# A change to a kernel

A Trainium2 kernel in Tile for eight cores. Each change is traced through the code before it is run; then its result is given, and at the end why.

## The inputs

From the reference program:

~~~python
kernel_name = 'mk_seq_preln_d1_jaxref_r8_d7b363'
_drawn_inputs = setup_float32
def setup_float32(seed: int=0):
    np.random.seed(seed)
    _w = jnp.asarray
    def _L0_attn_setup():
        import jax, jax.numpy as jnp
        import numpy as np
        NUM_HEADS = 16
        DIM = 128
        key = jax.random.key(0)
        kx, kwq, kbq, kwk, kbk = jax.random.split(key, 5)
        B, N, C = (2, 256, DIM)
        s = 1.0 / np.sqrt(C)
        return {'x': jax.random.normal(kx, (B, N, C), dtype=jnp.float32), 'Wq': jax.random.normal(kwq, (C, C), dtype=jnp.float32) * s, 'bq': jax.random.normal(kbq, (C,), dtype=jnp.float32) * 0.01, 'Wk': jax.random.normal(kwk, (C, C), dtype=jnp.float32) * s, 'bk': jax.random.normal(kbk, (C,), dtype=jnp.float32) * 0.01}
    _L0_attn_in = _L0_attn_setup()
    def _L0_ffn_setup():
        import jax, jax.numpy as jnp
        import numpy as np
        D_MODEL = 128
        N_EXPERTS = 8
        TOP_K = 2
        FFN_HIDDEN = 4 * D_MODEL
        key = jax.random.key(0)
        ks = jax.random.split(key, 6)
        def xavier(k, shape):
            fan_in, fan_out = (shape[-2], shape[-1])
            lim = jnp.sqrt(6.0 / (fan_in + fan_out))
            return jax.random.uniform(k, shape, jnp.float32, -lim, lim)
        x = jax.random.normal(ks[0], (4, 256, D_MODEL), jnp.float32)
        w_gate = xavier(ks[1], (N_EXPERTS, D_MODEL))
        W1 = xavier(ks[2], (N_EXPERTS, D_MODEL, FFN_HIDDEN))
        b1 = jnp.zeros((N_EXPERTS, FFN_HIDDEN), jnp.float32)
        W2 = xavier(ks[3], (N_EXPERTS, FFN_HIDDEN, D_MODEL))
        b2 = jnp.zeros((N_EXPERTS, D_MODEL), jnp.float32)
        return {'x': x, 'w_gate': w_gate, 'W1': W1, 'b1': b1, 'W2': W2, 'b2': b2}
    _L0_ffn_in = _L0_ffn_setup()
    _d = {'L0_attn_x': _L0_attn_in['x'], 'L0_attn_Wq': _L0_attn_in['Wq'], 'L0_attn_bq': _L0_attn_in['bq'], 'L0_attn_Wk': _L0_attn_in['Wk'], 'L0_attn_bk': _L0_attn_in['bk'], 'L0_ffn_w_gate': _L0_ffn_in['w_gate'], 'L0_ffn_W1': _L0_ffn_in['W1'], 'L0_ffn_b1': _L0_ffn_in['b1'], 'L0_ffn_W2': _L0_ffn_in['W2'], 'L0_ffn_b2': _L0_ffn_in['b2']}
    _x0 = _d['L0_attn_x']
    _d['L0_attn_x'] = jax.random.normal(jax.random.fold_in(jax.random.key(0), 1), (4, 512, 128), dtype=_x0.dtype)
    del _x0
    return _d
def setup_float32(seed=0):
    import zlib
    import numpy as np
    out = dict(_drawn_inputs(seed))
    spreads = {'L0_ffn_b1': (0.0, 0.1), 'L0_ffn_b2': (0.0, 0.1)}
    factors = {'L0_attn_bq': 37.686, 'L0_attn_bk': 3.684}
    for name, (base, spread) in spreads.items():
        noise = np.random.default_rng([zlib.crc32(name.encode()), seed]).standard_normal(out[name].shape)
        drawn = base * np.exp(spread * noise) if base else spread * noise
        out[name] = jnp.asarray(drawn.astype(out[name].dtype))
    for name, factor in factors.items():
        out[name] = (out[name] * factor).astype(out[name].dtype)
    return out
def setup_inputs():
    return {k: jnp.asarray(v).astype(jnp.bfloat16) for k, v in setup_float32(0).items()}
~~~

## The kernel

This version passes the check below.

~~~python
import numpy as np
import ml_dtypes
from concourse import mybir, bass
AF = mybir.ActivationFunctionType
ALU = mybir.AluOpType
AX = mybir.AxisListType
ET = mybir.EngineType
BF = mybir.dt.bfloat16
F32 = mybir.dt.float32
SCALE = 128.0 ** -0.5
EPS = 1e-5
def input_shard_spec():
    return {"L0_attn_x": (("core_a", "core_b"), None, None)}
def kernel(tc, ins, outs):
    nc = tc.nc
    out = outs[0]
    with (
        tc.sbuf_pool(name="cst", bufs=1) as cst,
        tc.sbuf_pool(name="wk", bufs=2) as wk,
        tc.sbuf_pool(name="wkp", bufs=3) as wkp,
        tc.psum_pool(name="ps_s", bufs=2) as ps_s,
        tc.psum_pool(name="ps_a", bufs=2) as ps_a,
        tc.psum_pool(name="ps_m", bufs=2) as ps_m,
    ):
        everyA = cst.tile([128, 8, 128], BF, name="everyA")
        everyB = cst.tile([128, 8, 128], BF, name="everyB")
        mineA = cst.tile([128, 128], BF, name="mineA")
        mineB = cst.tile([128, 128], BF, name="mineB")
        with tc.manual_schedule(engines={ET.PE, ET.Activation, ET.DVE, ET.Pool, ET.SP}):
            dsrc = cst.tile([128, 128], BF, name="dsrc")
            nc.vector.memset(dsrc[:], 1.0)
            ones = dsrc
            epst = cst.tile([128, 1], F32, name="epst")
            nc.vector.memset(epst[:], EPS)
            mhalf = cst.tile([128, 1], F32, name="mhalf")
            nc.vector.memset(mhalf[:], -0.5)
            brow = cst.tile([128, 2, 128], BF, name="brow")
            nc.vector.memset(brow[:], 0.0)
            bqm = cst.tile([128, 544], BF, name="bqm")
            nc.vector.memset(bqm[:], 0.0)
            wqm = cst.tile([128, 544], BF, name="wqm")
            nc.vector.memset(wqm[:], 0.0)
            half = nc.vector.snap(nc.vector.partition_id() % 2)
            x_sb = cst.tile([128, 2, 2, 128], BF, name="x_sb")
            nc.sync.dma_start(out=x_sb[:], in_=ins["L0_attn_x"][0].rearrange("(h p t) d -> p h t d", h=2, t=2))
            wkq = cst.tile([128, 2, 128], BF, name="wkq")
            c_dr = nc.inline_tensor(np.eye(128, dtype=np.float32).astype(ml_dtypes.bfloat16), name="c_ident")
            ident = cst.tile([128, 128], BF, name="ident")
            nc.sync.dma_start(out=ident[:], in_=c_dr[:, :])
            bkr = brow[:, 0, :]
            nc.sync.dma_start(out=brow[0:1, 1, :], in_=ins["L0_attn_bq"][:].unsqueeze(0))
            nc.sync.dma_start(out=brow[0:1, 0, :], in_=ins["L0_attn_bk"][:].unsqueeze(0))
            nc.sync.dma_start(out=wkq[:, 1, :], in_=ins["L0_attn_Wq"][:, :])
            nc.scalar.preload_act_table_set("natural_log_exp_and_others")
            nc.sync.dma_start(out=wkq[:, 0, :], in_=ins["L0_attn_Wk"][:, :])
            wg = cst.tile([8, 128], BF, name="wg")
            nc.sync.dma_start(out=wg[:], in_=ins["L0_ffn_w_gate"][:, :])
            b2t = cst.tile([8, 128], BF, name="b2t")
            nc.sync.dma_start(out=b2t[:], in_=ins["L0_ffn_b2"][:, :])
            b1r = cst.tile([64, 128], BF, name="b1r")
            for r in range(2):
                nc.sync.dma_start(out=b1r[32 * r:32 * r + 32, :], in_=ins["L0_ffn_b1"].rearrange("e (c p) -> (e c) p", c=4))
            w1 = cst.tile([128, 8, 512], BF, name="w1")
            nc.sync.dma_start(out=w1[:], in_=ins["L0_ffn_W1"].rearrange("e d h -> d e h"))
            w2 = cst.tile([128, 8, 4, 128], BF, name="w2")
            nc.sync.dma_start(out=w2[:], in_=ins["L0_ffn_W2"].rearrange("e (c p) d -> p e c d", c=4))
            kT = cst.tile([128, 4, 128], BF, name="kT")
            vaug = cst.tile([128, 4, 16, 10], BF, name="vaug")
            qm = cst.tile([128, 2, 4, 128], BF, name="qm")
            xown = cst.tile([128, 2, 128], BF, name="xown")
            def diag(a):
                return a.rearrange("p (j s) -> p j s", s=136)[:, :, 0:128].rearrange("p j (g c) -> p j g c", c=32)[:, :, :, 0:8]
            nc.gpsimd.memset(vaug[:, :, :, 8:10], 1.0)
            nc.gpsimd.tensor_copy(diag(bqm[0:1, :]), brow[0:1, 1, :].rearrange("p (g j d) -> p j g d", g=4, j=4))
            nc.gpsimd.tensor_copy(diag(wqm[:]), wkq[:, 1, :].rearrange("p (g j d) -> p j g d", g=4, j=4))
            def xs_v(i):
                return x_sb[:, bass.ds(half if i < 2 else 1 - half, 1), i % 2, :].squeeze(1)
            def dummy(o, n, start=False):
                while n > 0:
                    m = min(n, 512)
                    w = o.shape[-1]
                    m = min(m, w)
                    if m > 128:
                        m -= m % 128
                        nc.tensor.matmul(o[:, 0:m], lhsT=dsrc[:], rhs=dsrc[:].unsqueeze(1).to_broadcast([128, m // 128, 128]),
                                         start=start, stop=True, skip_group_check=True)
                    else:
                        nc.tensor.matmul(o[:, 0:m], lhsT=dsrc[:], rhs=dsrc[:, 0:m], start=start, stop=True, skip_group_check=True)
                    n -= m
            def dummy_ct(o, n):
                for cg in range(4):
                    nc.tensor.matmul(o[32 * cg:32 * cg + 32, 0:n], lhsT=dsrc[:, 0:32],
                                     rhs=dsrc[:, 0:64].unsqueeze(1).to_broadcast([128, n // 64, 64]), start=True, stop=True, skip_group_check=True)
            st = cst.tile([128, 4, 6], F32, name="st")
            mv = cst.tile([128, 4, 2], F32, name="mv")
            lg = cst.tile([128, 4], F32, name="lg")
            rs = cst.tile([128, 4], F32, name="rs")
            xn = cst.tile([128, 4, 128], BF, name="xn")
            xnT = cst.tile([128, 4, 128], BF, name="xnT")
            wup = ps_s.tile([128, 1024], F32, name="s")
            dummy(wup[:, 0:512], 3200, True)
            nc.vector.bn_stats(st[:, 0, :], xs_v(0))
            nc.vector.bn_stats(st[:, 1, :], xs_v(1))
            nc.vector.bn_aggr(mv[:, 0, :], st[:, 0, :])
            nc.scalar.activation(lg[:, 0:1], mv[:, 0, 1:2], AF.Ln, bias=epst[:])
            nc.scalar.activation(rs[:, 0:1], lg[:, 0:1], AF.Exp, scale=-0.5)
            nc.vector.bn_stats(st[:, 2, :], xs_v(2))
            nc.vector.bn_stats(st[:, 3, :], xs_v(3))
            for i in range(1, 4):
                nc.vector.bn_aggr(mv[:, i, :], st[:, i, :])
            nc.scalar.activation(lg[:, 1:4], mv[:, 1:4, 1], AF.Ln, bias=epst[:])
            nc.scalar.activation(rs[:, 1:4], lg[:, 1:4], AF.Exp, scale=-0.5)
            def norm(i):
                nc.vector.tensor_scalar(xn[:, i, :], xs_v(i), mv[:, i, 0:1], rs[:, i:i + 1], op0=ALU.subtract, op1=ALU.mult)
            norm(0)
            def q_proj(pq, j, js, t):
                nc.tensor.matmul(pq[:, j, :], lhsT=wqm[:, 128 * js:128 * js + 128], rhs=xnT[:, t, :],
                                 start=False, stop=True, skip_group_check=True)
            def q_bias(pq, j, js):
                nc.tensor.matmul(pq[:, j, :], lhsT=bqm[:, 128 * js:128 * js + 128], rhs=ones[:],
                                 start=(j == 0), stop=False, skip_group_check=True)
            pq = [ps_a.tile([128, 2, 128], F32, name="acc") for _ in range(2)]
            for b in range(2):
                for j in range(2):
                    q_bias(pq[b], j, 2 * b + j)
            pk = ps_m.tile([128, 2, 128], F32, name="m")
            nc.tensor.matmul(pk[:, 0, :], lhsT=bkr, rhs=ones[:], start=True, stop=False, skip_group_check=True)
            dummy(wup[:, 0:512], 128, True)
            pt0 = ps_m.tile([128, 128], BF, name="m")
            nc.tensor.transpose(pt0[:], xn[:, 0, :], ident[:])
            nc.vector.tensor_copy(xnT[:, 0, :], pt0[:])
            dummy(wup[:, 0:512], 384, True)
            nc.tensor.matmul(pk[:, 0, :], lhsT=wkq[:, 0, :], rhs=xnT[:, 0, :], start=False, stop=True, skip_group_check=True)
            for b in range(2):
                for j in range(2):
                    q_proj(pq[b], j, 2 * b + j, 0)
            norm(1)
            nc.scalar.activation(kT[:, 0, :], pk[:, 0, :], AF.Copy)
            nc.vector.tensor_copy(qm[:, 0, 0:2, :], pq[0][:])
            nc.scalar.activation(qm[:, 0, 2:4, :], pq[1][:], AF.Copy)
            def tile_T(i, n):
                pt = ps_m.tile([128, n, 128], BF, name="m")
                for k in range(n):
                    nc.tensor.transpose(pt[:, k, :], xn[:, i + k, :], ident[:])
                nc.vector.tensor_copy(xnT[:, i:i + n, :], pt[:])
            def tile_K(i, n):
                p = ps_m.tile([128, n, 128], F32, name="m")
                pf = p[:].rearrange("p a b -> p (a b)")
                nc.tensor.matmul(p[:], lhsT=bkr, rhs=ones[:].unsqueeze(1).to_broadcast([128, n, 128]), start=True, stop=False, skip_group_check=True)
                nc.tensor.matmul(pf, lhsT=wkq[:, 0, :], rhs=xnT[:, i:i + n, :].rearrange("p a b -> p (a b)"), start=False, stop=True, skip_group_check=True)
                nc.vector.tensor_copy(kT[:, i:i + n, :], p[:])
            def tile_V(i):
                p = ps_m.tile([128, 128], F32, name="m")
                nc.tensor.matmul(p[:], lhsT=ones[:], rhs=bkr, start=True, stop=False, skip_group_check=True)
                nc.tensor.matmul(p[:], lhsT=xnT[:, i, :], rhs=wkq[:, 0, :], start=False, stop=True, skip_group_check=True)
                nc.vector.tensor_copy(vaug[:, i, :, 0:8], p[:].rearrange("p (h d) -> p h d", d=8))
            def q_B(half_):
                p = ps_m.tile([128, 2, 128], F32, name="m")
                for j in range(2):
                    q_bias(p, j, 2 * half_ + j)
                for j in range(2):
                    q_proj(p, j, 2 * half_ + j, 1)
                nc.vector.tensor_copy(qm[:, 1, 2 * half_:2 * half_ + 2, :], p[:])
            tri = cst.tile([128, 8, 8], F32, name="tri")
            en = cst.tile([128, 8], F32, name="en")
            b1T = cst.tile([128, 32], F32, name="b1T")
            wgT = cst.tile([128, 8], BF, name="wgT")
            def late_const():
                nc.gpsimd.memset(tri[:], 0.0)
                for e in range(1, 8):
                    nc.gpsimd.memset(tri[:, e, 0:e], 1.0)
                nc.gpsimd.memset(en[:], float(np.exp(1.0)))
                pt = ps_m.tile([128, 8], BF, name="m")
                nc.tensor.transpose(pt[:], wg[:], ident[0:8, 0:8])
                nc.vector.tensor_copy(wgT[:], pt[:])
            def late_const2():
                pb = ps_m.tile([128, 32], BF, name="m")
                nc.tensor.transpose(pb[:], b1r[0:32, :], ident[0:32, 0:32])
                nc.vector.tensor_copy(b1T[:], pb[:])
                nc.vector.tensor_copy(xown[:, 0, :], xs_v(0))
                nc.vector.tensor_copy(xown[:, 1, :], xs_v(1))
            batches = [(t, kc, gp) for t in range(2) for kc in range(4) for gp in range(2)]
            DUMMY = {0: 256, 1: 256, 2: 256, 5: 448, 6: 448, 7: 192, 8: 192, 9: 448, 10: 448, 11: 384}
            stiles, ptiles, av, avd = {}, {}, {}, {}
            def emit_S(i):
                t, kc, gp = batches[i]
                s = ps_s.tile([128, 2, 4, 128], F32, name="s")
                for g2 in range(2):
                    g = 2 * gp + g2
                    nc.tensor.matmul(s[:, g2, :, :], lhsT=kT[32 * g:32 * g + 32, kc, :], rhs=qm[32 * g:32 * g + 32, t, :, :],
                                     start=True, stop=True, skip_group_check=True)
                stiles[i] = s
            def emit_exp(i):
                s = stiles[i]
                p = wkp.tile([128, 8, 128], BF, name="p")
                nc.scalar.activation(p[:], s[:].rearrange("p a b c -> p (a b) c"), AF.Exp, scale=SCALE)
                ptiles[i] = p
            xy = [None, None]
            def av_init(f):
                xy[f] = ps_a.tile([128, 2, 2, 128], F32, name="acc")
                nc.vector.memset(xy[f][:], 0.0)
            def emit_AV(i):
                t, kc, gp = batches[i]
                p = ptiles[i]
                for hh in range(8):
                    cg, j = hh % 4, hh // 4
                    nc.tensor.matmul(xy[gp][32 * cg:32 * cg + 9, t, j, :], lhsT=vaug[:, kc, 8 * gp + 4 * j + cg, 0:9], rhs=p[:, hh, :],
                                     start=False, stop=(kc == 3), skip_group_check=True)
            R = {}
            avs, avt = {}, {}
            def av_copy(t, f):
                if f == 0:
                    avs[t] = wk.tile([128, 4, 128], BF, name="avs")
                nc.vector.tensor_copy(avs[t][:, 2 * f:2 * f + 2, :], xy[f][:, t])
            def av_T(t, f):
                avt[t, f] = ps_m.tile([128, 2, 128], BF, name="m")
                for j in range(2):
                    nc.tensor.transpose(avt[t, f][:, j, :], avs[t][:, 2 * f + j, :], ident[:])
            def resid(t, f):
                if f == 0:
                    R[t] = {"x2": wk.tile([128, 128], F32, name="x2")}
                src = avt[t, f][:].rearrange("p j (g c) -> p j g c", c=32)
                rc = wk.tile([128, 2, 4], F32, name="rc")
                nc.vector.reciprocal(rc[:], src[:, :, :, 8])
                x2 = R[t]["x2"][:, 64 * f:64 * f + 64]
                nc.vector.tensor_tensor(out=x2.rearrange("p (j g c) -> p j g c", j=2, g=4), in0=src[:, :, :, 0:8],
                                        in1=rc[:].unsqueeze(3).to_broadcast([128, 2, 4, 8]), op=ALU.mult)
                nc.vector.tensor_tensor(out=x2, in0=x2, in1=xown[:, t, 64 * f:64 * f + 64], op=ALU.add)
            def ln2_a(t):
                r = R[t]
                st2 = wk.tile([128, 6], F32, name="st2")
                mv2 = wk.tile([128, 2], F32, name="mv2")
                nc.vector.bn_stats(st2[:], r["x2"][:])
                nc.vector.bn_aggr(mv2[:], st2[:])
                rs2 = wk.tile([128, 1], F32, name="rs2")
                ve2 = wk.tile([128, 1], F32, name="ve2")
                nc.vector.tensor_scalar(ve2[:], mv2[:, 1:2], EPS, None, op0=ALU.add)
                nc.gpsimd.tensor_tensor(out=rs2[:], in0=ve2[:], in1=mhalf[:], op=ALU.pow)
                r["mv"], r["rs"] = mv2, rs2
            def ln2_b(t):
                r = R[t]
                xn2 = wk.tile([128, 128], BF, name="xn2")
                nc.vector.tensor_scalar(xn2[:], r["x2"][:], r["mv"][:, 0:1], r["rs"][:], op0=ALU.subtract, op1=ALU.mult)
                r["xn"] = xn2
            def xT(t):
                r = R[t]
                p = ps_m.tile([128, 128], BF, name="m")
                nc.tensor.transpose(p[:], r["xn"][:], ident[:])
                r["xT"] = wk.tile([128, 128], BF, name="xn2T")
                nc.vector.tensor_copy(r["xT"][:], p[:])
            def gate_lg(t):
                r = R[t]
                lgp = ps_m.tile([128, 8], F32, name="m")
                nc.tensor.matmul(lgp[:], lhsT=r["xT"][:], rhs=wgT[:], start=True, stop=True, skip_group_check=True)
                lg2 = wk.tile([128, 8], F32, name="lg2")
                nc.vector.tensor_copy(lg2[:], lgp[:])
                mx = wk.tile([128, 1], F32, name="mx")
                nc.vector.reduce_max(mx[:], lg2[:], axis=AX.X)
                ls = wk.tile([128, 8], F32, name="ls")
                nc.vector.tensor_scalar(ls[:], lg2[:], mx[:], None, op0=ALU.subtract)
                ex = wk.tile([128, 8], F32, name="ex")
                nc.gpsimd.tensor_tensor(out=ex[:], in0=en[:], in1=ls[:], op=ALU.pow)
                r["lg"], r["ex"] = lg2, ex
            def gate_rank(t):
                r = R[t]
                e = nc.gpsimd if t == 0 else nc.vector
                lj = r["lg"][:].unsqueeze(1).to_broadcast([128, 8, 8])
                le = r["lg"][:].unsqueeze(2).to_broadcast([128, 8, 8])
                gt = wk.tile([128, 8, 8], F32, name="gt")
                nc.vector.tensor_tensor(out=gt[:], in0=lj, in1=le, op=ALU.is_gt)
                eq = wk.tile([128, 8, 8], F32, name="eq")
                nc.vector.tensor_tensor(out=eq[:], in0=lj, in1=le, op=ALU.is_equal)
                e.tensor_tensor(out=eq[:], in0=eq[:], in1=tri[:], op=ALU.mult)
                e.tensor_tensor(out=gt[:], in0=gt[:], in1=eq[:], op=ALU.add)
                r["gt"] = gt
            def gate_w(t):
                r = R[t]
                rk = wk.tile([128, 8], F32, name="rk")
                nc.vector.reduce_sum(rk[:], r["gt"][:], axis=AX.X)
                r["rk"] = rk
                sm = wk.tile([128, 1], F32, name="sm")
                nc.vector.reduce_sum(sm[:], r["ex"][:], axis=AX.X)
                rsm = wk.tile([128, 1], F32, name="rsm")
                nc.vector.reciprocal(rsm[:], sm[:])
                cw = wk.tile([128, 8], F32, name="cw")
                nc.vector.tensor_scalar(cw[:], r["rk"][:], 1.5, rsm[:], op0=ALU.is_lt, op1=ALU.mult)
                nc.vector.tensor_tensor(out=cw[:], in0=cw[:], in1=r["ex"][:], op=ALU.mult)
                cwb = wk.tile([128, 8], BF, name="cwb")
                nc.vector.tensor_copy(cwb[:], cw[:])
                r["cw"], r["cwb"] = cw, cwb
            def gate_b2a(t):
                r = R[t]
                pc = ps_m.tile([8, 128], BF, name="m")
                nc.tensor.transpose(pc[:], r["cwb"][:], ident[:])
                r["cwT"] = wk.tile([8, 128], BF, name="cwT")
                nc.vector.tensor_copy(r["cwT"][:], pc[:])
            def gate_b2b(t):
                r = R[t]
                r["pb"] = ps_m.tile([128, 128], F32, name="m")
                nc.tensor.matmul(r["pb"][:], lhsT=r["cwT"][:], rhs=b2t[:], start=True, stop=True, skip_group_check=True)
            def comb_b2(t):
                nacc = wk.tile([128, 128], F32, name="accs")
                nc.vector.tensor_tensor(out=nacc[:], in0=acc[t], in1=R[t]["pb"][:], op=ALU.add)
                acc[t] = nacc[:]
            def w1_bias(h, e, r):
                nc.tensor.matmul(h, lhsT=b1r[32 * r:32 * r + 32, :],
                                 rhs=ident[32 * r:32 * r + 32, 32 * r + 4 * e:32 * r + 4 * e + 4].unsqueeze(2).to_broadcast([32, 4, 128]),
                                 start=True, stop=False, skip_group_check=True)
            def w1_main(h, e, x2T, first=False):
                for c in range(4):
                    nc.tensor.matmul(h[:, c, :], lhsT=w1[:, e, 128 * c:128 * c + 128], rhs=x2T[:],
                                     start=(first and c == 0), stop=True, skip_group_check=True)
            hA = cst.tile([128, 8, 4, 128], BF, name="hA")
            preh = {}
            def preA(e):
                preA_pe(e)
                preA_dve(e)
            def preA_pe(e):
                h = ps_m.tile([128, 4, 128], F32, name="m")
                w1_main(h, e, R[0]["xT"], True)
                preh[e] = h
            def preA_dve(e):
                h = preh[e]
                nc.vector.tensor_tensor(out=hA[:, e, :, :], in0=h[:], in1=b1T[:, 4 * e:4 * e + 4].unsqueeze(2).to_broadcast([128, 4, 128]), op=ALU.add)
            hB = {}
            def w1_psum(t, q):
                h = ps_s.tile([128, 2, 4, 128], F32, name="s")
                for e2 in range(2):
                    w1_bias(h[:, e2], 2 * q + e2, e2)
                hB[t, q] = h
            def w1_go(t, q):
                for e2 in range(2):
                    w1_main(hB[t, q][:, e2], 2 * q + e2, R[t]["xT"])
            pre = {8: [lambda: av_T(0, 1), lambda: resid(0, 1), lambda: ln2_a(0), lambda: ln2_b(0)]}
            pre[12] = [lambda: gate_lg(0), lambda: gate_rank(0), lambda: preA(0)]
            extras = {
                0: [lambda: tile_V(1)],
                1: [lambda: tile_V(2)],
                2: [lambda: tile_V(3)],
                3: [lambda: q_B(0)],
                4: [lambda: q_B(1)],
                5: [late_const],
                6: [lambda: av_copy(0, 0), late_const2],
                7: [lambda: av_T(0, 0), lambda: av_copy(0, 1), lambda: resid(0, 0)],
                11: [lambda: xT(0)],
                13: [lambda: preA(1)],
                14: [lambda: av_copy(1, 0), lambda: preA(2)],
                15: [lambda: av_copy(1, 1), lambda: av_T(1, 0), lambda: resid(1, 0)],
            }
            tile_T(1, 1)
            dummy(wup[:, 0:512], 1152, True)
            emit_S(0)
            emit_S(1)
            emit_exp(0)
            norm(2)
            norm(3)
            tile_K(1, 1)
            av_init(0)
            tile_T(2, 2)
            tile_K(2, 2)
            tile_V(0)
            av_init(1)
            for i in range(16):
                if i + 1 < 16:
                    emit_exp(i + 1)
                if i + 2 < 16:
                    emit_S(i + 2)
                for f in pre.get(i, []):
                    f()
                emit_AV(i)
                if i in DUMMY:
                    dm = ps_m.tile([128, 512], F32, name="m")
                    dummy_ct(dm[:], DUMMY[i])
                for f in extras.get(i, []):
                    f()
            nc.scalar.preload_act_table(AF.Gelu)
            def w2_main(y, e4, e, ge, first):
                for c in range(4):
                    nc.tensor.matmul(y[:, e4, :], lhsT=ge[:, c, :], rhs=w2[:, e, c, :],
                                     start=(first and c == 0), stop=(c == 3), skip_group_check=True)
            def combine(t, y, e4, e, acc, mine):
                last = (t == 0 and e == 3) or (t == 1 and e == 7)
                nacc = mine[:] if last else wk.tile([128, 128], F32, name="accs")[:]
                nc.vector.scalar_tensor_tensor(out=nacc, in0=y[:, e4, :], scalar=R[t]["cw"][:, e:e + 1], in1=acc,
                                               op0=ALU.mult, op1=ALU.add)
                return nacc
            y = {}
            def gelu(t, q):
                ge = wkp.tile([128, 2, 4, 128], BF, name="ge")
                src = hA[:, 2 * q:2 * q + 2, :, :] if (t == 0 and q < 2) else hB[t, q][:]
                nc.scalar.activation(ge[:], src, AF.Gelu)
                return ge
            def w2_q(t, q, ge):
                new = (t, q // 2) not in y
                if new:
                    y[t, q // 2] = ps_a.tile([128, 4, 128], F32, name="acc")
                for e2 in range(2):
                    w2_main(y[t, q // 2], 2 * (q % 2) + e2, 2 * q + e2, ge[:, e2], new and e2 == 0)
            acc = {}
            def comb(t, q, mine):
                for e2 in range(2):
                    e = 2 * q + e2
                    acc[t] = combine(t, y[t, e // 4], e % 4, e, acc.get(t, R[t]["x2"][:]), mine)
            preA_pe(3)
            w1_psum(0, 2)
            av_T(1, 1)
            resid(1, 1)
            ln2_a(1)
            preA_dve(3)
            ln2_b(1)
            w1_go(0, 2)
            w1_psum(0, 3)
            w1_go(0, 3)
            ge = {}
            for q in (0, 2, 3, 1):
                ge[q] = gelu(0, q)
            w2_q(0, 0, ge[0])
            w2_q(0, 2, ge[2])
            xT(1)
            gate_w(0)
            w1_psum(1, 0)
            w1_go(1, 0)
            gate_lg(1)
            gate_b2a(0)
            comb(0, 0, mineA)
            gate_rank(1)
            comb(0, 2, mineA)
            w1_psum(1, 1)
            w2_q(0, 3, ge[3])
            gate_b2b(0)
            comb_b2(0)
            w1_go(1, 1)
            comb(0, 3, mineA)
            w2_q(0, 1, ge[1])
            comb(0, 1, mineA)
            gate_w(1)
            for q in range(4):
                ge = gelu(1, q)
                if q + 2 < 4:
                    w1_psum(1, q + 2)
                    w1_go(1, q + 2)
                if q == 1:
                    gate_b2a(1)
                w2_q(1, q, ge)
                if q == 1:
                    gate_b2b(1)
                    comb(1, 0, mineB)
                    comb(1, 1, mineB)
                    comb_b2(1)
                elif q:
                    comb(1, q, mineB)
        ov = out.rearrange("b (h p t) d -> p (b h) t d", h=2, t=2)
        for t, (mn, ev) in enumerate(((mineA, everyA), (mineB, everyB))):
            with tc.collective(replica_groups=[list(range(8))], shared_outs=[ev[:]], sems=1) as cc:
                (recv,) = cc.sems
                cc.remote_dma_broadcast_einops(ev[:], mn[:], remote_sem=recv, repeat="R p f -> S p R f")
                cc.wait_inc(recv, 16, acquire=[ev[:]])
            nc.sync.dma_start(out=ov[:, :, t, :], in_=ev[:])
~~~

## The check

Each version is built for the chip and then run in the instruction-level simulator with its race detector on. The run must end, and the outputs must be finite and agree with the reference within bounds. A version can fail by a data race, a semaphore race, a deadlock, NaN or inf, wrong values, a read of memory that it has not written, or a refusal by the build. The simulator fills memory that was never written with NaN and refuses most reads of bytes that still belong to an earlier tile. Tile gives a tile its slot at its first write; tiles of one tag take their slots in the order in which the code first writes them, while other ready work may be reordered; a deadlock over slots is found when the kernel is built. The race detector takes semaphore waits and drains, with what follows from them, as order. Queue order serves between TensorE's matmuls and transposes, except in the row-tile case below; on another engine it does not order a compute instruction's write after an earlier compute instruction's read, whatever the distance. It also counts as data races, when nothing orders them, two engines on one PSUM bank and 32-partition quadrant, reads included; two matmuls from different row tiles of one tiling mode into one bank and quadrant; and two Pool instructions in which different Q7 cores both read or both write the same 16 partitions, the cores being counted from each operand's start partition. A wait on an engine's compute instruction covers its earlier compute instructions. Most reads of SBUF or PSUM bytes last written under another tensor's name are refused, padding included.

## Change 1, to the kernel above

~~~diff
--- before.py
+++ after.py
@@ -17,7 +17,7 @@
     with (
         tc.sbuf_pool(name="cst", bufs=1) as cst,
         tc.sbuf_pool(name="wk", bufs=2) as wk,
-        tc.sbuf_pool(name="wkp", bufs=3) as wkp,
+        tc.sbuf_pool(name="wkp", bufs=4) as wkp,
         tc.psum_pool(name="ps_s", bufs=2) as ps_s,
         tc.psum_pool(name="ps_a", bufs=2) as ps_a,
         tc.psum_pool(name="ps_m", bufs=2) as ps_m,
@@ -213,19 +213,19 @@
                     avs[t] = wk.tile([128, 4, 128], BF, name="avs")
                 nc.vector.tensor_copy(avs[t][:, 2 * f:2 * f + 2, :], xy[f][:, t])
             def av_T(t, f):
-                avt[t, f] = ps_m.tile([128, 2, 128], BF, name="m")
+                if f == 0:
+                    avt[t] = ps_m.tile([128, 4, 128], BF, name="m")
                 for j in range(2):
-                    nc.tensor.transpose(avt[t, f][:, j, :], avs[t][:, 2 * f + j, :], ident[:])
-            def resid(t, f):
-                if f == 0:
-                    R[t] = {"x2": wk.tile([128, 128], F32, name="x2")}
-                src = avt[t, f][:].rearrange("p j (g c) -> p j g c", c=32)
-                rc = wk.tile([128, 2, 4], F32, name="rc")
+                    nc.tensor.transpose(avt[t][:, 2 * f + j, :], avs[t][:, 2 * f + j, :], ident[:])
+            def resid(t):
+                x2t = wk.tile([128, 128], F32, name="x2")
+                R[t] = {"x2": x2t}
+                src = avt[t][:].rearrange("p j (g c) -> p j g c", c=32)
+                rc = wk.tile([128, 4, 4], F32, name="rc")
                 nc.vector.reciprocal(rc[:], src[:, :, :, 8])
-                x2 = R[t]["x2"][:, 64 * f:64 * f + 64]
-                nc.vector.tensor_tensor(out=x2.rearrange("p (j g c) -> p j g c", j=2, g=4), in0=src[:, :, :, 0:8],
-                                        in1=rc[:].unsqueeze(3).to_broadcast([128, 2, 4, 8]), op=ALU.mult)
-                nc.vector.tensor_tensor(out=x2, in0=x2, in1=xown[:, t, 64 * f:64 * f + 64], op=ALU.add)
+                nc.vector.tensor_tensor(out=x2t[:].rearrange("p (j g c) -> p j g c", j=4, g=4), in0=src[:, :, :, 0:8],
+                                        in1=rc[:].unsqueeze(3).to_broadcast([128, 4, 4, 8]), op=ALU.mult)
+                nc.vector.tensor_tensor(out=x2t[:], in0=x2t[:], in1=xown[:, t, :], op=ALU.add)
             def ln2_a(t):
                 r = R[t]
                 st2 = wk.tile([128, 6], F32, name="st2")
@@ -299,9 +299,9 @@
                 r["pb"] = ps_m.tile([128, 128], F32, name="m")
                 nc.tensor.matmul(r["pb"][:], lhsT=r["cwT"][:], rhs=b2t[:], start=True, stop=True, skip_group_check=True)
             def comb_b2(t):
-                nacc = wk.tile([128, 128], F32, name="accs")
-                nc.vector.tensor_tensor(out=nacc[:], in0=acc[t], in1=R[t]["pb"][:], op=ALU.add)
-                acc[t] = nacc[:]
+                nacc = wk.tile([128, 128], F32, name="accs0")
+                nc.vector.tensor_tensor(out=nacc[:], in0=acc[t][0], in1=R[t]["pb"][:], op=ALU.add)
+                acc[t][0] = nacc[:]
             def w1_bias(h, e, r):
                 nc.tensor.matmul(h, lhsT=b1r[32 * r:32 * r + 32, :],
                                  rhs=ident[32 * r:32 * r + 32, 32 * r + 4 * e:32 * r + 4 * e + 4].unsqueeze(2).to_broadcast([32, 4, 128]),
@@ -331,22 +331,9 @@
             def w1_go(t, q):
                 for e2 in range(2):
                     w1_main(hB[t, q][:, e2], 2 * q + e2, R[t]["xT"])
-            pre = {8: [lambda: av_T(0, 1), lambda: resid(0, 1), lambda: ln2_a(0), lambda: ln2_b(0)]}
-            pre[12] = [lambda: gate_lg(0), lambda: gate_rank(0), lambda: preA(0)]
-            extras = {
-                0: [lambda: tile_V(1)],
-                1: [lambda: tile_V(2)],
-                2: [lambda: tile_V(3)],
-                3: [lambda: q_B(0)],
-                4: [lambda: q_B(1)],
-                5: [late_const],
-                6: [lambda: av_copy(0, 0), late_const2],
-                7: [lambda: av_T(0, 0), lambda: av_copy(0, 1), lambda: resid(0, 0)],
-                11: [lambda: xT(0)],
-                13: [lambda: preA(1)],
-                14: [lambda: av_copy(1, 0), lambda: preA(2)],
-                15: [lambda: av_copy(1, 1), lambda: av_T(1, 0), lambda: resid(1, 0)],
-            }
+            def D(n):
+                dm = ps_m.tile([128, 512], F32, name="m")
+                dummy_ct(dm[:], n)
             tile_T(1, 1)
             dummy(wup[:, 0:512], 1152, True)
             emit_S(0)
@@ -354,101 +341,136 @@
             emit_exp(0)
             norm(2)
             norm(3)
+            av_init(0)
             tile_K(1, 1)
-            av_init(0)
             tile_T(2, 2)
+            av_init(1)
             tile_K(2, 2)
-            tile_V(0)
-            av_init(1)
-            for i in range(16):
-                if i + 1 < 16:
-                    emit_exp(i + 1)
-                if i + 2 < 16:
-                    emit_S(i + 2)
-                for f in pre.get(i, []):
+            steps = {
+                2: [lambda: tile_V(0)],
+                3: [lambda: emit_AV(0), lambda: D(192), lambda: tile_V(1)],
+                4: [lambda: emit_AV(1), lambda: D(192), lambda: tile_V(2)],
+                5: [lambda: emit_AV(2), lambda: D(192), lambda: tile_V(3)],
+                6: [lambda: emit_AV(3), lambda: q_B(0)],
+                7: [lambda: emit_AV(4), lambda: q_B(1)],
+                8: [lambda: emit_AV(5), lambda: emit_AV(6), lambda: D(192), lambda: av_copy(0, 0)],
+                9: [lambda: emit_AV(7), lambda: D(384), late_const2, lambda: av_copy(0, 1)],
+                10: [lambda: av_T(0, 0), lambda: av_T(0, 1), lambda: resid(0), lambda: ln2_a(0), lambda: emit_AV(8), lambda: D(192)],
+                11: [lambda: emit_AV(9), lambda: D(448), late_const],
+                12: [lambda: ln2_b(0), lambda: emit_AV(10), lambda: D(448)],
+                13: [lambda: emit_AV(11), lambda: D(320), lambda: xT(0)],
+                14: [lambda: gate_lg(0), lambda: gate_rank(0), lambda: preA(0), lambda: emit_AV(12)],
+                15: [lambda: emit_AV(13), lambda: preA(1)],
+            }
+            for i in range(2, 16):
+                emit_exp(i - 1)
+                emit_S(i)
+                for f in steps[i]:
                     f()
-                emit_AV(i)
-                if i in DUMMY:
-                    dm = ps_m.tile([128, 512], F32, name="m")
-                    dummy_ct(dm[:], DUMMY[i])
-                for f in extras.get(i, []):
-                    f()
+            emit_exp(15)
+            emit_AV(14)
+            av_copy(1, 0)
+            w1_psum(0, 2)
+            emit_AV(15)
+            av_copy(1, 1)
+            w1_go(0, 2)
+            av_T(1, 0)
+            av_T(1, 1)
+            resid(1)
+            ln2_a(1)
+            gate_w(0)
+            ln2_b(1)
             nc.scalar.preload_act_table(AF.Gelu)
-            def w2_main(y, e4, e, ge, first):
-                for c in range(4):
-                    nc.tensor.matmul(y[:, e4, :], lhsT=ge[:, c, :], rhs=w2[:, e, c, :],
-                                     start=(first and c == 0), stop=(c == 3), skip_group_check=True)
-            def combine(t, y, e4, e, acc, mine):
-                last = (t == 0 and e == 3) or (t == 1 and e == 7)
-                nacc = mine[:] if last else wk.tile([128, 128], F32, name="accs")[:]
-                nc.vector.scalar_tensor_tensor(out=nacc, in0=y[:, e4, :], scalar=R[t]["cw"][:, e:e + 1], in1=acc,
-                                               op0=ALU.mult, op1=ALU.add)
-                return nacc
-            y = {}
+            y, acc, gel, cnt = {}, {}, {}, [0]
+            def gelu_later(t, q):
+                return lambda: gelu(t, q)
             def gelu(t, q):
-                ge = wkp.tile([128, 2, 4, 128], BF, name="ge")
-                src = hA[:, 2 * q:2 * q + 2, :, :] if (t == 0 and q < 2) else hB[t, q][:]
-                nc.scalar.activation(ge[:], src, AF.Gelu)
-                return ge
-            def w2_q(t, q, ge):
-                new = (t, q // 2) not in y
-                if new:
-                    y[t, q // 2] = ps_a.tile([128, 4, 128], F32, name="acc")
+                g = wkp.tile([128, 2, 4, 128], BF, name="ge")
+                src = hA[:, 2 * q:2 * q + 2, :, :] if (t == 0 and q == 0) else hB[t, q][:]
+                nc.scalar.activation(g[:], src, AF.Gelu)
+                gel[t, q] = g
+            def w2_q(t, q):
+                g = gel[t, q]
+                pool, nm = ((ps_a, "acc"), (ps_a, "acc"), (ps_m, "m"))[cnt[0] % 3]
+                cnt[0] += 1
+                y[t, q] = pool.tile([128, 2, 128], F32, name=nm)
                 for e2 in range(2):
-                    w2_main(y[t, q // 2], 2 * (q % 2) + e2, 2 * q + e2, ge[:, e2], new and e2 == 0)
-            acc = {}
-            def comb(t, q, mine):
-                for e2 in range(2):
-                    e = 2 * q + e2
-                    acc[t] = combine(t, y[t, e // 4], e % 4, e, acc.get(t, R[t]["x2"][:]), mine)
-            preA_pe(3)
-            w1_psum(0, 2)
-            av_T(1, 1)
-            resid(1, 1)
-            ln2_a(1)
-            preA_dve(3)
-            ln2_b(1)
-            w1_go(0, 2)
+                    for c in range(4):
+                        nc.tensor.matmul(y[t, q][:, e2, :], lhsT=g[:, e2, c, :], rhs=w2[:, 2 * q + e2, c, :],
+                                         start=(e2 == 0 and c == 0), stop=(c == 3), skip_group_check=True)
+            def stt(t, q, e2, in1, dst):
+                sc = R[t]["cw"][:, 2 * q + e2:2 * q + e2 + 1]
+                if in1 is None:
+                    nc.vector.tensor_scalar(dst, y[t, q][:, e2, :], sc, None, op0=ALU.mult)
+                else:
+                    nc.vector.scalar_tensor_tensor(out=dst, in0=y[t, q][:, e2, :], scalar=sc, in1=in1, op0=ALU.mult, op1=ALU.add)
+            def comb(t, q, mine=None):
+                a = acc.setdefault(t, [R[t]["x2"][:], None])
+                if mine is None:
+                    for e2 in range(2):
+                        n = wk.tile([128, 128], F32, name="accs%d" % e2)
+                        stt(t, q, e2, a[e2], n[:])
+                        a[e2] = n[:]
+                else:
+                    n = wk.tile([128, 128], F32, name="accs0")
+                    stt(t, q, 0, a[0], n[:])
+                    stt(t, q, 1, n[:], mine[:])
+            def merge(t):
+                a = acc[t]
+                n = wk.tile([128, 128], F32, name="accs0")
+                nc.vector.tensor_tensor(out=n[:], in0=a[0], in1=a[1], op=ALU.add)
+                a[0], a[1] = n[:], None
             w1_psum(0, 3)
             w1_go(0, 3)
             ge = {}
             for q in (0, 2, 3, 1):
-                ge[q] = gelu(0, q)
-            w2_q(0, 0, ge[0])
-            w2_q(0, 2, ge[2])
+                ge[q] = gelu_later(0, q)
+            ge[0]()
+            ge[2]()
+            w2_q(0, 0)
+            w1_psum(0, 1)
+            w1_go(0, 1)
+            ge[3]()
+            ge[1]()
             xT(1)
-            gate_w(0)
             w1_psum(1, 0)
+            gate_lg(1)
             w1_go(1, 0)
-            gate_lg(1)
+            gate_rank(1)
+            gelu(1, 0)
+            comb(0, 0)
+            w1_psum(1, 1)
+            w1_go(1, 1)
+            gelu(1, 1)
+            w2_q(0, 2)
+            comb(0, 2)
             gate_b2a(0)
-            comb(0, 0, mineA)
-            gate_rank(1)
-            comb(0, 2, mineA)
-            w1_psum(1, 1)
-            w2_q(0, 3, ge[3])
+            w2_q(0, 3)
             gate_b2b(0)
+            w1_psum(1, 2)
+            w1_go(1, 2)
+            gelu(1, 2)
             comb_b2(0)
-            w1_go(1, 1)
-            comb(0, 3, mineA)
-            w2_q(0, 1, ge[1])
+            comb(0, 3)
+            w2_q(0, 1)
+            merge(0)
             comb(0, 1, mineA)
+            w2_q(1, 0)
+            w1_psum(1, 3)
+            w1_go(1, 3)
+            gelu(1, 3)
             gate_w(1)
-            for q in range(4):
-                ge = gelu(1, q)
-                if q + 2 < 4:
-                    w1_psum(1, q + 2)
-                    w1_go(1, q + 2)
-                if q == 1:
-                    gate_b2a(1)
-                w2_q(1, q, ge)
-                if q == 1:
-                    gate_b2b(1)
-                    comb(1, 0, mineB)
-                    comb(1, 1, mineB)
-                    comb_b2(1)
-                elif q:
-                    comb(1, q, mineB)
+            w2_q(1, 1)
+            gate_b2a(1)
+            comb(1, 0)
+            comb(1, 1)
+            w2_q(1, 2)
+            gate_b2b(1)
+            comb_b2(1)
+            comb(1, 2)
+            w2_q(1, 3)
+            merge(1)
+            comb(1, 3, mineB)
         ov = out.rearrange("b (h p t) d -> p (b h) t d", h=2, t=2)
         for t, (mn, ev) in enumerate(((mineA, everyA), (mineB, everyB))):
             with tc.collective(replica_groups=[list(range(8))], shared_outs=[ev[:]], sems=1) as cc:
~~~

### Trace

1. Hunks in order.
 - `wkp` goes from 3 to 4 slots (tags `p`, `ge`).
 - `avt[t]` becomes one `[128, 4, 128]` bf16 PSUM tile, and `resid(t)` handles all heads at once.
 - `comb_b2` writes tag `accs0` and `acc[t][0]`.
 - `pre`/`extras` give way to `steps`, with helper `D(n)`; the `av_init` calls move earlier.
 - `emit_AV` lags `emit_exp` by more steps.
 - In the tail, each `y[t, q]` is `[128, 2, 128]` F32, rotating over `ps_a`, `ps_a`, `ps_m`.
 - The sums split into `accs0`/`accs1` with `merge`; experts 2 and 3 of t=0 go through `hB[0, 1]` instead of `hA`.

2. Space. `p` and `ge` are each 2048 bytes per partition, so four slots of both make 16 KiB, up from 12. The `accs1` tag adds 1 KiB. The large constants (`w1`, `w2`, `hA`, 8 KiB each) leave the total far below the limit. PSUM stays at `s` 2×2 banks, `acc` 2 and `m` 2, which is 8; `avt[t]` takes 1 KiB of one bank.

3. Is there a deadlock on `p`? `exp(i-1)` is emitted at step i and takes the slot of p(i-5).
 - exp(4), step 5: needs AV(0), step 3.
 - exp(7), step 8: needs AV(3), step 6.
 - exp(9), step 10: needs AV(5), step 8.
 - exp(14), step 15: needs AV(10), step 12.
 - exp(15), after the loop: needs AV(11), step 13.
 Every reader is emitted earlier. Closed.

4. Tag `s`. The first tiles are `wup`, S0, S1; S(i) reuses the slot of S(i-2), whose exp is already emitted: at step 2, `emit_exp(1)` precedes S(2) and exp(0) precedes the loop. In the tail, (0,2) takes S14's slot and (0,3) takes S15's, both after their exps. Then (0,1) follows `ge[2]()`, (1,0) follows `ge[3]()`, (1,1) follows `ge[1]()`, (1,2) follows `gelu(1, 0)`, and (1,3) follows `gelu(1, 1)`. Each release is emitted before the next first write.

5. Tag `ge`, order (0,0), (0,2), (0,3), (0,1), (1,0), (1,1), (1,2), (1,3). The fifth needs `w2_q(0, 0)`, emitted before. The sixth, `gelu(1, 1)`, needs (0,2)'s slot, but `w2_q(0, 2)` comes after it in the text. Does this form a cycle? ACT stops at `gelu(1, 1)`. Before `w2_q(0, 2)`, PE has `w1_go(1, 1)`, which waits on `gelu(0, 1)`, already ahead on ACT. `w2_q(0, 2)` itself needs `gelu(0, 2)` and `xy[1]`'s slot, freed by `av_copy(1, 1)`. Nothing ahead of it, on PE or on DVE, depends on `gelu(1, 1)`. PE reaches it, the slot frees and ACT continues. No cycle. The seventh follows `w2_q(0, 3)`, the eighth `w2_q(0, 1)`.

6. Tag `acc` by `cnt`: 0→(0,0), 1→(0,2), 3→(0,1), 4→(1,0), 6→(1,2), 7→(1,3); cnt 2 and 5 give (0,3) and (1,1) to `m`. y(0,1) needs `comb(0, 0)`, y(1,0) needs `comb(0, 2)`, y(1,2) needs `comb(0, 1, mineA)` and y(1,3) needs `comb(1, 0)`: all earlier. At the start `av_init(0)` waits for the `pq[0]` copy on DVE and `av_init(1)` for the `pq[1]` copy on ACT, ahead of every exp.

7. Tag `m` in the tail: preA(0), preA(1), avt[1], xT(1), lgp(1), pc(0), y(0,3), pb(0), y(1,1), pc(1), pb(1). y(1,1) needs pb(0) freed by `comb_b2(0)`; pc(1) needs y(0,3) freed by `comb(0, 3)`; pb(1) needs pc(1) freed by the copy in `gate_b2a(1)`. All come earlier in the text, and their inputs come from earlier PE work. `avt[t]` is filled by two adjacent `av_T` calls before `resid`, with no other `m` tile between. Holds.

8. Do attention inputs exist in time? V(0) at step 2 precedes AV(0) at 3; V(1) at 3 precedes AV(2) at 5; V(2) at 4 precedes AV(4) at 7; V(3) at 5 precedes AV(6) at 8. `q_B(0)` and `q_B(1)` (steps 6, 7) precede S(8), the first t=1 batch. `av_copy(0, 0)` follows AV(6) and `av_copy(0, 1)` follows AV(7). AV(8) writes the same bank of `xy[0]` at step 10; DVE read against PE write in one bank of one tensor is ordered by Tile. `av_copy(1, f)` follow AV(14) and AV(15). `xown` and `b1T` are written at step 9, used at 10 and 14; `wgT`, `tri`, `en` at 11, used at 14.

9. Zero seeding: `av_init` writes 0.0, and the AV matmuls have `start=False`. The Trainium skill's PSUM page says that on trn2 a zero seed is right whether the written bit is set or clear. For y, only `e2 == 0 and c == 0` starts; that clears the bank, so the e2=1 columns overwrite first and then add. Transposes of even unit-step bf16 runs overwrite their own columns. These sums stand.

10. `resid` shapes: src is `[128, 4, 4, 32]`, rc `[128, 4, 4]`, output j=4, g=4, c=8 making 128 columns. Head 8gp+4j+cg lands at 64f+32j+8cg, the old placement. Column 8 holds the row sums from `vaug`'s ones. x2 is written whole before the residual add.

11. `hA` now holds only experts 0 and 1; `gelu` reads `hA[:, 0:2]` for q=0 and `hB[0, 1]` for q=1. That bank's bias comes from `w1_bias` with e=2, 3 (identity columns 8 to 15 from each base), starting over all 512 columns, then `w1_main` adds. Row tiles 0 and 32 write separate banks, e2=0 and 1.

12. Sums. For t=0: q0 puts x2 plus expert 0 in `accs0` and expert 1 in `accs1` through `tensor_scalar`; q2, b2 and q3 follow; `merge` leaves None in a[1]; q1 finishes through `accs0` into `mineA`. All eight experts and b2 appear once. For t=1: q0, q1, b2, q2, merge, q3 into `mineB`. `accs0` #3 reuses #1 only after #2's operation has read it; later ones likewise. `cw` is written by `gate_w` before each `comb`. PSUM supplies one tensor input per DVE operation; `merge` is SBUF only, all from partition 0.

13. `D` values 192, 320, 384 and 448 divide by 64, and its four column groups write disjoint partitions. Does the Gelu preload come too early? It follows `emit_exp(15)`, the last exp, and the second LayerNorm and gate use Pool `pow`.

14. Forecast: no failing access found. The riskiest is `gelu(1, 1)` taking a slot whose reader `w2_q(0, 2)` is issued later; it closes because PE reaches `w2_q(0, 2)` without needing that Gelu. The version should pass.

Verdict before the run: it passes the check (chance of passing: 88 in 100).

### Result

The version passed the check.

## Why change 1 passed

A near version read memory that it had not written, or went out of bounds:

~~~text
concourse.bass_interp.WorkerFailure: Worker process crashed during simulation: 1 (exit code 1), 2 (exit code 1), 3 (exit code 1), 4 (exit code 1), 5 (exit code 1), 6 (exit code 1), 7 (exit code 1), 8 (exit code 1)
Worker 1 raised RuntimeError: Attempt to read data for sbuf tensor xown_156 (id: 27) accessed memory that's uninitialized
(The other workers' errors are in this exception's `raised`, and on stderr.)
~~~

From that version to this one:

~~~diff
--- before.py
+++ after.py
@@ -355,7 +355,7 @@
                 7: [lambda: emit_AV(4), lambda: q_B(1)],
                 8: [lambda: emit_AV(5), lambda: emit_AV(6), lambda: D(192), lambda: av_copy(0, 0)],
-                9: [lambda: emit_AV(7), lambda: D(384), late_const, lambda: av_copy(0, 1)],
+                9: [lambda: emit_AV(7), lambda: D(384), late_const2, lambda: av_copy(0, 1)],
                 10: [lambda: av_T(0, 0), lambda: av_T(0, 1), lambda: resid(0), lambda: ln2_a(0), lambda: emit_AV(8), lambda: D(192)],
-                11: [lambda: emit_AV(9), lambda: D(448), late_const2],
+                11: [lambda: emit_AV(9), lambda: D(448), late_const],
                 12: [lambda: ln2_b(0), lambda: emit_AV(10), lambda: D(448)],
                 13: [lambda: emit_AV(11), lambda: D(320), lambda: xT(0)],
~~~

The place where the near version broke was the first read of `xown`. In step 10, `resid(0)` runs `in1=xown[:, t, :]`. The only writers of `xown` are the last two lines of `late_const2`: `nc.vector.tensor_copy(xown[:, 0, :], xs_v(0))` and its twin for index 1. Step 9 calls `late_const2`, so both writes are traced before that read.

The near version called `late_const` at 9 and `late_const2` at 11, one step after `resid(0)`. Its message, `sbuf tensor xown_156 ... uninitialized`, names the buffer; the reader was `resid(0)`, since only `resid` reads `xown` and `resid(1)` comes after step 11. The rule, from the message and the check, is that for most reads the bytes must be written before they are read; a dependency follows the order in which the code is written.

The swap costs nothing elsewhere. `wgT`, `tri` and `en`, now made at 11, are first used by `gate_lg(0)` and `gate_rank(0)` at 14; `b1T`, made at 9, is first used by `preA(0)` at 14.

The slot rotation also holds: `gelu(1, 1)` takes the slot that `w2_q(0, 2)` reads, and PE reaches `w2_q(0, 2)` without needing that Gelu. The passing build settles that no slot deadlock exists. The pass shows nothing about a chip (not run).

The trace in hindsight. The forecast was right. Step 8 decided it: `xown` written at step 9, used at 10, which is exactly what the near version broke. Step 14 called `gelu(1, 1)` the riskiest access; its closing in step 5 recounts correctly, and the build settles that doubt.

Too broad: step 1, "`emit_AV` lags `emit_exp` by more steps". The lag is two only for AV 0 to AV 5 (exp 2 with AV 0, exp 7 with AV 5); from AV 6, also in step 8, it is one, as before. False: step 11, "identity columns 8 to 15 from each base". Expert 2 uses 8 to 11 from base 0, expert 3 uses 12 to 15 from base 32 (columns 44 to 47). Neither touches the outcome.

To carry over. When a schedule table moves helper calls that fill constants between steps, list what each helper writes and check that its step comes before the first step that reads each buffer, here `xown` in `resid(0)`.
